# A change to a kernel

A Trainium2 kernel in raw Bass. Each change is traced through the code before it is run; then its result is given, and at the end why.

## The inputs

From the reference program:

~~~python
kernel_name = 'mk_metaformer_d1_conv_nchw768_r4_93a065'
~~~

The reference program's inputs, by name, type and shape:

~~~text
x: float32 [8, 192, 16, 16]
L0_conv_Wq: float32 [192, 192]
L0_conv_Wk: float32 [192, 192]
L0_conv_Wv: float32 [192, 192]
L0_conv_Wb: float32 [192, 12]
L0_conv_Wo: float32 [192, 192]
L0_ffn_gate_w: float32 [8, 192]
L0_ffn_gate_b: float32 [8]
L0_ffn_w_fc: float32 [8, 768, 192]
L0_ffn_b_fc: float32 [8, 768]
L0_ffn_w_proj: float32 [8, 192, 768]
L0_ffn_b_proj: float32 [8, 192]
~~~

## The kernel

This version passes the check below. Parts that the changes do not touch are left out, as marked.

~~~python
from contextlib import ExitStack
import concourse.bass as bass
from concourse import mybir
B, C, L = 8, 192, 256
TP = 128
NT = B * L // TP
H, D, CH = 12, 16, 16
NC = L // CH
HC = C // 2
KVW = 2 * H * D
QBW = H * D + H
E, HID = 8, 768
# ... lines 13 to 17 left out
NX = B * L // WIDE
TR0 = TB0 + E
TS0 = TR0 + TP
EB0 = TS0 + NT
IO0 = EB0 + E * E
DI0 = IO0 + TP
PI0 = DI0 + 2 * NT
DM0 = PI0 + 1
# ... lines 26 to 33 stand in the diff
def program(nc, x, consts, wqkvb, wo, gate, wfc, bias, wproj, out):
    f32, f16 = mybir.dt.float32, mybir.dt.float16
    ALU, ACT, AX = mybir.AluOpType, mybir.ActivationFunctionType, mybir.AxisListType
    ds = bass.ds
    ctx = ExitStack()
    with ctx:
        def sb(name, shape, dt=f32):
            return ctx.enter_context(nc.sbuf_tensor(name, shape, dt))
# ... lines 42 to 44 left out
        def sem(name):
            semaphores.append(held_by[0].enter_context(nc.semaphore(name)))
            return semaphores[-1]
        s_cst = sem("s_cst")
        def sem2(name):
            return [sem(f"{name}{u}") for u in range(2)]
# ... lines 51 to 53 left out
        d_n = dram("d_n", (NT, TP, C))
        d_mt = dram("d_mt", (NT, TP, C))
        d_pt = dram("d_pt", (NT, TP, 2 * C))
        d_q = dram("d_q", (NT, TP, C))
        d_x = dram("d_x", (TP, NT, 2 * C), f16)
        d_b = dram("d_b", (2, E * (HID + C)), f16)
# ... lines 60 to 72 left out
        woh = sb("woh", [HC, 2, C], f16)
        wol = sb("wol", [HC, 2, C], f16)
        ps = ctx.enter_context(nc.psum_tensor("ps", [128, 8, 512], f32))
        last_n = sb("last_n", [128, CH, LH, CH])
        last_m = sb("last_m", [128, CH, LH, CH])
        prod = sb("prod", [128, LH * CH * CH // 4])
        last_ld = ctx.enter_context(nc.semaphore("last_ld"))
# ... lines 80 to 105 stand in the diff
        s_bn, s_mv, s_sq, s_rs = sem("s_bn"), sem("s_mv"), sem("s_sq"), sem("s_rs")
        s_dv = sem("s_dv")
        s_eps = sem("s_eps")
        started = [0]
        def start_at_one(eng, end=None):
            end = len(semaphores) if end is None else end
            for s in semaphores[started[0]:end]:
                eng.sem_inc(s, ONE)
            started[0] = end
        def by_constant(eng, *values):
            for value in values:
                if not isinstance(value, int):
                    eng.compute_val(ONE + value)
            eng.wait_ge(s_cst, ONE + 16)
        def norm_statistics(chain, eps_done, lo, hi):
            me, mo = st_sb[:, lo:hi, 1], st_sb[:, lo:hi, 4]
            mn, ta, tb = mean[:, lo:hi], tmpa[:, lo:hi], tmpb[:, lo:hi]
            chain(nc.vector.tensor_tensor(mn, me, mo, ALU.add))
            chain(nc.vector.tensor_scalar(mn, mn, 0.5, None, ALU.mult))
            chain(nc.vector.tensor_tensor(ta, me, mn, ALU.subtract))
            chain(nc.vector.tensor_tensor(ta, ta, ta, ALU.mult))
            chain(nc.vector.tensor_tensor(tb, st_sb[:, lo:hi, 2], st_sb[:, lo:hi, 5], ALU.add))
            nc.vector.scalar_tensor_tensor(ta, tb, 1.0 / C, ta, ALU.mult, ALU.add).then_inc(eps_done, 1)
        with ExitStack() as mix:
            def sbm(name, shape, dt=f32):
                return mix.enter_context(nc.sbuf_tensor(name, shape, dt))
            tw = [sbm(f"tw{u}", [128, 2, C]) for u in range(2)]
            tTh = [sbm(f"tTh{u}", [HC, 2, 2, TP], f16) for u in range(2)]
            tTl = [sbm(f"tTl{u}", [HC, 2, 2, TP], f16) for u in range(2)]
            wqkvb_sb = sbm("wqkvb_sb", [HC, 2, KVW + QBW])
            wqh = sbm("wqh", [HC, 2, KVW + QBW], f16)
            wql = sbm("wql", [HC, 2, KVW + QBW], f16)
            kvw = [sbm(f"kvw{u}", [128, 2, H, 2 * D]) for u in range(2)]
            qw = [sbm(f"qw{u}", [128, 2, H, D]) for u in range(2)]
            qn = [sbm(f"qn{u}", [128, 2, H, 2 * D]) for u in range(2)]
            sqw = [sbm(f"sqw{u}", [128, 2, 2 * H, D]) for u in range(2)]
            ssw = [sbm(f"ssw{u}", [128, 2, 2 * H]) for u in range(2)]
            rnw = [sbm(f"rnw{u}", [128, 2, 2 * H]) for u in range(2)]
            kqT = [sbm(f"kqT{u}", [128, 3, 2, TP]) for u in range(2)]
            early_s = sbm("early_s", [1, 4])
# ... lines 146 to 153 stand in the diff
            sn_done = sem("sn_done")
            sq_done, ss_done, bt_done, rn_done, qn_in = (sem("sq_done"), sem("ss_done"), sem("bt_done"),
                                                         sem("rn_done"), sem("qn_in"))
            kn_done = sem("kn_done")
            kT_filled, qT_filled, kT_out, qT_out = (sem("kT_filled"), sem("qT_filled"), sem("kT_out"),
                                                    sem("qT_out"))
            g_done, g_out, nb_in, n_ready = sem2("g_done"), sem("g_out"), sem("nb_in"), sem2("n_ready")
            st_kv, st_n, st_pt, st_q = sem2("st_kv"), sem2("st_n"), sem2("st_pt"), sem2("st_q")
            pads = sem("pads")
            def first_use(b):
                return isinstance(b, int) and b < 2
            def batch_steps(eng, step, before_last_two=None):
                with eng.Fori(0, B // 2 - 1) as r:
                    step(2 * r, 0, r, 2)
                    step(2 * r + 1, 1, r, 2)
                if before_last_two:
                    before_last_two()
# ... lines 171 to 178 stand in the diff
                    start_at_one(sp)
                    for part, (lo, hi) in enumerate(PARTS):
                        sp.dma_start(x_sb[:, lo:hi, :], x.rearrange("p (t c) -> p t c", t=NT)[:, lo:hi, :])\
                            .then_inc(s_x[part], 16)
                        if part == 0:
                            sp.dma_start(wqkvb_sb[:, :, :], wqkvb.rearrange("p (a n) -> p a n", a=2)).then_inc(s_w, 16)
                            sp.dma_start(cst[:, :], consts).then_inc(s_cst, 16)
# ... lines 186 to 193 left out
                    def step(b, u, n, ahead):
                        if ahead:
                            store_kvq(b + 1, 1 - u, n + u)
                        for j in range(2):
                            by_constant(sp, b + 1)
                            sp.wait_ge(n_ready[j], ONE + b + 1)
                            sp.dma_start(d_n[ds(2 * b + j, 1), :, :].rearrange("t p c -> (t p) c"),
                                         nw[j][:, :, :, :].rearrange("p a r i -> p (a r i)")).then_inc(st_n[j], 16)
                            sp.dma_start(d_pt[ds(2 * b + j, 1), :, :].rearrange("t p c -> (t p) c"),
                                         ptw[j][:, :, :, :].rearrange("p a r i -> p (a r i)")).then_inc(st_pt[j], 16)
# ... lines 204 to 225 stand in the diff
                    nc.gpsimd.memset(eps_c[:, 1:2], 1e-5).then_inc(s_eps, 1)
                    for u in range(2):
# ... lines 228 to 237 stand in the diff
                                                tw[u][:, :, :], ALU.add).then_inc(t_added, 1)
                    def squares(b, u):
                        pool.wait_ge(kv_out, ONE + 2 * b + 2)
                        pool.wait_ge(qb_out, ONE + 2 * b + 2)
                        pool.wait_ge(ss_done, ONE + b)
                        nc.gpsimd.tensor_tensor(sqw[u][:, :, 0:H, :], kvw[u][:, :, :, 0:D],
                                                kvw[u][:, :, :, 0:D], ALU.mult).then_inc(sq_done, 1)
                        nc.gpsimd.tensor_tensor(sqw[u][:, :, H:2 * H, :], qw[u][:, :, :, :],
                                                qw[u][:, :, :, :], ALU.mult).then_inc(sq_done, 1)
                    def step(b, u, n, ahead):
                        if ahead == 2:
# ... lines 249 to 260 stand in the diff
                    def deviation(part):
                        lo, hi = PARTS[part]
                        act.wait_ge(s_mv, ONE + part + 1)
                        nc.scalar.activation(rstd[:, lo:hi], tmpa[:, lo:hi], ACT.Sqrt, bias=eps_c[:, 0:1])\
                            .then_inc(s_sq, 1)
                    nc.scalar.activation(early_s[:, 0:1], eps_c[0:1, 0:1], ACT.Sqrt)
                    act.wait_ge(s_w, ONE + 16)
# ... lines 268 to 299 left out
                    def step(b, u, n, ahead):
                        if ahead:
                            out_kvq(b + 1, 1 - u, n + u)
                        for j in range(2):
                            act.wait_ge(g_done[j], ONE + b)
                            for k, (filled, taken) in enumerate(((kT_filled, kT_out), (qT_filled, qT_out))):
                                act.wait_ge(filled, ONE + 2 * b + j + 1)
                                nc.scalar.activation(kqT[j][:, :, k, :],
                                                     ps[:, 1 - k, 0:3 * TP].rearrange("p (a n) -> p a n", a=3),
                                                     ACT.Copy).then_inc(taken, 1)
                        if ahead:
                            lengths(b + 1, 1 - u)
                        if ahead == 2:
                            out_tT(b + 2, u)
                        if ahead:
                            nc.scalar.activation(early_s[:, 2:3], eps_c[0:1, 0:1], ACT.Silu)
# ... lines 316 to 321 left out
                    batch_steps(act, step)
                @block.vector
                def _(dve):
                    count = [0]
                    def chain(ins):
                        count[0] += 1
                        ins.then_inc(s_dv, 1)
                        dve.wait_ge(s_dv, ONE + count[0])
                    def moments(part):
                        lo, hi = PARTS[part]
                        dve.wait_ge(s_x[part], ONE + 16)
                        for t in range(lo, hi):
# ... lines 334 to 336 left out
                        norm_statistics(chain, s_mv, lo, hi)
                    def inverse_deviation(part):
                        lo, hi = PARTS[part]
                        dve.wait_ge(s_sq, ONE + part + 1)
                        nc.vector.reciprocal(rstd[:, lo:hi], rstd[:, lo:hi]).then_inc(s_rs, 1)
# ... lines 342 to 344 left out
                    nc.vector.tensor_tensor(wql[:, :, :], wqkvb_sb[:, :, :], wqh[:, :, :], ALU.subtract).then_inc(wq_low, 1)
                    inverse_deviation(0)
                    dve.wait_ge(s_cst, ONE + 16)
                    def tokens(b, u):
# ... lines 349 to 351 left out
                        for j in range(2):
                            last = nc.vector.tensor_scalar(tw[u][:, j, :],
                                                           x_sb[:, ds(2 * b + j, 1), :].rearrange("p t c -> p (t c)"),
                                                           mean[:, ds(2 * b + j, 1)], rstd[:, ds(2 * b + j, 1)],
                                                           ALU.subtract, ALU.mult)
                        last.then_inc(t_ready, 1)
                    def low_t(b, u):
# ... lines 359 to 361 left out
                        nc.vector.tensor_tensor(tTl[u][:, :, :, :].rearrange("p a b n -> p (a b n)"), ps[0:HC, 0, :],
                                                tTh[u][:, :, :, :].rearrange("p a b n -> p (a b n)"), ALU.subtract)\
# ... lines 364 to 382 left out
                    def scores_out(b, j):
# ... lines 384 to 386 left out
                        dve.wait_ge(st_n[j], ONE + 16 * b)
# ... lines 388 to 395 left out
                        nc.vector.tensor_tensor(nw[j][:, :, :, :], gm[:, :, :, 0:CH], gm[:, :, :, CH:2 * CH], ALU.add)\
                            .then_inc(nb_in, 1)
                        dve.wait_ge(nb_in, ONE + 2 * b + j + 1)
                        nc.vector.tensor_tensor(
                            nw[j][:, :, :, :].rearrange("p a r i -> p (a r) i"),
                            nw[j][:, :, :, :].rearrange("p a r i -> p (a r) i"),
                            beta[:, ds(2 * b + j, 1), :].rearrange("p t h -> p (t h)").unsqueeze(2)
                            .broadcast_to([128, H, CH]), ALU.mult).then_inc(n_ready[j], 1)
                    def step(b, u, n, ahead):
                        if ahead == 2:
# ... lines 406 to 432 stand in the diff
                    moments(1)
                    sums(0, 0)
                    dve.wait_ge(pads, ONE + 2)
                    norm(0, 0)
                    low_t(1, 1)
                    inverse_deviation(1)
                    for b in range(B):
                        step(b, b % 2, b // 2, 2 if b + 2 < B else 1 if b + 1 < B else 0)
                @block.tensor
                def _(pe):
# ... lines 443 to 456 left out
                    def products(bank, j, u, first, width):
                        k = 0
                        for hf in range(2):
                            for ts, ws in ((tTh, wqh), (tTl, wqh), (tTh, wql)):
                                last = nc.tensor.matmul(ps[:, bank, 0:width], ts[u][:, j, hf, :],
                                                        ws[:, hf, first:first + width], start=(k == 0), stop=(k == 5))
# ... lines 463 to 471 left out
                    def step(b, u, n, ahead):
                        if ahead:
                            project(b + 1, 1 - u)
                        pe.wait_ge(kn_done, ONE + b + 1)
                        for j in range(2):
                            for k, (src, filled, taken) in enumerate(((kvw[u], kT_filled, kT_out),
                                                                      (qn[u], qT_filled, qT_out))):
                                pe.wait_ge(taken, ONE + 2 * b + j)
                                if j == 0 and k == 1:
                                    pe.wait_ge(tT_out, ONE + b + 1 + (ahead > 0))
                                for a in range(3):
                                    last = nc.tensor.transpose(
                                        ps[:, 1 - k, a * TP:(a + 1) * TP],
                                        src[:, j, 4 * a:4 * a + 4, :].rearrange("p h d -> p (h d)"), ident)
                                last.then_inc(filled, 1)
                        for j in range(2):
                            by_constant(pe, 2 * b + j + 1, 2 * b + j)
                            pe.wait_ge(kT_out, ONE + 2 * b + j + 1)
                            pe.wait_ge(qT_out, ONE + 2 * b + j + 1)
                            pe.wait_ge(g_out, ONE + 2 * b + j)
                            for a in range(3):
                                for g in range(4):
                                    for q in range(4):
                                        rows, cols = slice(32 * q, 32 * q + D), slice(32 * g, 32 * g + 32)
                                        last = nc.tensor.matmul(ps[cols, 4 + q, 64 * a:64 * a + 64],
                                                                kqT[j][rows, a, 0, cols], kqT[j][rows, a, :, cols],
                                                                start=True, stop=True)
                            last.then_inc(g_done[j], 1)
                            if j == 0 and ahead == 2:
                                token_transposes(b + 2, u)
# ... lines 502 to 505 left out
                    batch_steps(pe, step)
# ... lines 507 to 514 left out
        w_up = [sb(f"w_up{k}", [128, E, HID], f16) for k in range(5)]
        pjh = sb("pjh", [128, E, HB * C], f16)
        pjl = sb("pjl", [128, E, HB * C], f16)
        u32 = mybir.dt.uint32
        CK, CT, CP = 0, 1, 2
        take = sb("take", [128, ST], u32)
        give = sb("give", [128, ST], u32)
        bpw = sb("bpw", [2, E, C], f16)
        ones = sb("ones", [128, TP], f16)
        ident16 = sb("ident16", [128, TP], f16)
        xb = [sb(f"xb{u}", [66, WIDE], f16) for u in range(2)]
# ... lines 526 to 533 stand in the diff
        gtl = sb("gtl", [HC + 1, 2, E], f16)
        gts = sb("gts", [HC + 1, 2, E])
        bq = sb("bq", [64, E * (HID + C) // 64])
        bqh = sb("bqh", [64, E * (HID + C) // 64], f16)
        bql = sb("bql", [64, E * (HID + C) // 64], f16)
        tri = sb("tri", [128, TP], f16)
        st_x = [sem(f"st_x{u}") for u in range(4)]
        s_rt, ex_in, ex_done, s_bp = sem("s_rt"), sem("ex_in"), sem("ex_done"), sem("s_bp")
        tk_done, rk_done, hot, met_part = sem("tk_done"), sem("rk_done"), sem("hot"), sem("met_part")
        xw_done, x_t, xh_done, xl_done, sc_done, sc_out, r16_high, r16_done = (
            [sem(f"{name}{u}") for u in range(4)]
            for name in ("xw_done", "x_t", "xh_done", "xl_done", "sc_done", "sc_out", "r16_high", "r16_done"))
        xs_t, xs_in, xb_in, fc_done, hw_done, hh_done, hl_done, dn_done, yo_done = (
# ... lines 547 to 553 stand in the diff
                return scan.enter_context(nc.sbuf_tensor(name, shape, dt))
            def of(name):
                return ctx.enter_context(nc.semaphore(name))
            DEEP = 2
            mtc = [sbs(f"mtc{v}", [128, H, CH]) for v in range(DEEP)]
            kvt = [sbs(f"kvt{v}", [128, H, 2 * D]) for v in range(DEEP)]
            qt = [sbs(f"qt{v}", [128, H, D]) for v in range(DEEP)]
            pt = [sbs(f"pt{v}", [128, H, 2 * CH]) for v in range(DEEP)]
            mb = [sbs(f"mb{u}", [128, H, 2, CH]) for u in range(2)]
# ... lines 563 to 571 left out
            oTh = [sbs(f"oTh{u}", [HC, 2, TP], f16) for u in range(2)]
            oTl = [sbs(f"oTl{u}", [HC, 2, TP], f16) for u in range(2)]
            zero = sbs("zero", [32, 512], f16)
# ... lines 575 to 585 left out
            ws_done, u_done, ku_done, s_ready, o_done, ow_done, o_t, oh_done, ol_done, y_done, y_out, bn_done = (
                of("ws_done"), of("u_done"), of("ku_done"), of("s_ready"), of("o_done"), of("ow_done"), of("o_t"),
                of("oh_done"), of("ol_done"), of("y_done"), of("y_out"), of("bn_done"))
            state = ps[:, 0:4, 0:C]
            with nc.Block() as block:
                @block.sync
                def _(sp):
# ... lines 593 to 599 stand in the diff
                        sp.dma_start(mtc[c % DEEP][:, :, :].rearrange("p h i -> p (h i)"), d_mt[c, :, :])\
                            .then_inc(ld_m[c % DEEP], 16)
                    inverse_in(0)
                    for c in range(NC):
                        v = c % DEEP
                        if c == 6:
                            sp.wait_ge(last_inv, 2 * (CH - 1))
                            store_lanes(sp, last_m, QT - 1, last_st)
# ... lines 608 to 621 left out
                def _(pool):
# ... lines 623 to 632 left out
                    def spread(dst, src, done):
# ... lines 634 to 637 left out
                        last.then_inc(done, 1)
                    nc.gpsimd.memset(zero[:, :], 0.0).then_inc(zu, 1)
                    for c in range(NC):
# ... lines 641 to 645 left out
                        if c == 0:
# ... lines 647 to 649 left out
                            nc.gpsimd.tensor_tensor(wol[:, :, :], wo_sb[:, :, :], woh[:, :, :], ALU.subtract)\
                                .then_inc(wo_l, 1)
                        elif c % 2 == 1 and c >= 5:
                            expert_in((c - 1) // 2)
                    done = [0]
                    def chain(ins):
                        done[0] += 1
                        ins.then_inc(g_prep, 1)
                        pool.wait_ge(g_prep, done[0])
# ... lines 659 to 667 stand in the diff
                    chain(nc.gpsimd.tensor_copy(tile16[:, :], cst[:, DI0:DI0 + 2 * NT]))
                    chain(nc.gpsimd.tensor_scalar(bq[:, :], bq[:, :], WSCALE / 8, 8.0, ALU.mult, ALU.mult))
                    chain(nc.gpsimd.tensor_copy(bqh[:, :], bq[:, :]))
                    chain(nc.gpsimd.tensor_tensor(bql[:, :], bq[:, :], bqh[:, :], ALU.subtract))
                    chain(nc.gpsimd.tensor_copy(ident16[:, :], ident))
                    for u in range(2):
                        chain(nc.gpsimd.memset(xb[u][64:66, :], 1.0))
                @block.vector
                def _(dve):
                    def spread_m(c):
                        u, v = c % 2, c % DEEP
                        dve.wait_ge(ld_m[v], 16 * (c // DEEP + 1))
                        nc.vector.tensor_tensor(mtc[v][:, :, :], mtc[v][:, :, :],
                                                beta[:, c, :].unsqueeze(2).broadcast_to([128, H, CH]), ALU.mult)\
# ... lines 682 to 685 left out
                        nc.vector.tensor_tensor(
                            mb[u][:, :, :, :], mtc[v][:, :, :].unsqueeze(2).broadcast_to([128, H, 2, CH]),
                            cst[:, MP0:MP0 + 2].unsqueeze(1).unsqueeze(3).broadcast_to([128, H, 2, CH]), ALU.mult)\
                            .then_inc(mb_done, 1)
                    def expert_low(i):
                        e, w = i // 2, i // 2 % 2
                        if i % 2 == 0:
                            dve.wait_ge(fs_hi, 4 * e + 2)
                            nc.vector.scalar_tensor_tensor(w_up[3][:, e, :], fcs[w][:, 0:HID], WSCALE, w_up[0][:, e, :],
                                                           ALU.mult, ALU.subtract).then_inc(fs_lo, 1)
                        else:
                            dve.wait_ge(fs_hi, 4 * e + 4)
                            nc.vector.scalar_tensor_tensor(w_up[4][0:64, e, :], fcs[w][0:64, HID:2 * HID], WSCALE,
                                                           w_up[1][0:64, e, :], ALU.mult, ALU.subtract).then_inc(fs_lo, 1)
                            nc.vector.scalar_tensor_tensor(pjl[:, e, :], pjs[w][:, :], WSCALE, pjh[:, e, :],
                                                           ALU.mult, ALU.subtract).then_inc(fs_lo, 1)
                    def o_low(c):
# ... lines 703 to 705 left out
                        nc.vector.tensor_tensor(oTl[c % 2][:, :, :].rearrange("p a n -> p (a n)"), ps[0:HC, 7, 0:2 * TP],
                                                oTh[c % 2][:, :, :].rearrange("p a n -> p (a n)"), ALU.subtract)\
                            .then_inc(ol_done, 1)
                    def y_in(c):
                        dve.wait_ge(y_done, c + 1)
                        nc.vector.scalar_tensor_tensor(r_sb[:, c, :], ps[:, 7, 2 * TP:2 * TP + C], 1.0 / WSCALE, r_sb[:, c, :],
                                                       ALU.mult, ALU.add).then_inc(y_out, 1)
                        dve.wait_ge(y_out, c + 1)
                        nc.vector.bn_stats(st_sb[:, c, :], r_sb[:, c, :]).then_inc(bn_done, 1)
                    nc.vector.memset(s_sb[0][:, :, :, :], 0.0).then_inc(s_ready, 1)
# ... lines 716 to 723 stand in the diff
                        dve.wait_ge(ws_done, c + 1)
                        if c >= 2:
                            dve.wait_ge(o_done, c - 1)
                        nc.vector.tensor_tensor(uo[u][:, :], ub[u][:, :, :].rearrange("p h d -> p (h d)"), ps[:, 5, 0:C],
                                                ALU.subtract).then_inc(u_done, 1)
                        if c:
                            o_low(c - 1)
# ... lines 731 to 734 left out
                            if c:
                                dve.wait_ge(o_done, c)
                            nc.vector.tensor_tensor(
                                s_sb[1 - u][:, :, :, :], state.rearrange("p b (g n) -> p b g n", n=GW),
                                cst[:, HM0:HM0 + GW].unsqueeze(1).unsqueeze(1).broadcast_to([128, 4, HG, GW]), ALU.mult)\
                                .then_inc(s_ready, 1)
                        if c >= 2:
# ... lines 742 to 749 stand in the diff
                    y_in(NC - 1)
                    dve.wait_ge(fs_lo, 3 * E)
                    dve.wait_ge(bn_done, NC)
                    count = [0]
                    def chain(ins):
                        count[0] += 1
                        ins.then_inc(mv2, 1)
                        dve.wait_ge(mv2, count[0])
# ... lines 758 to 845 left out
                def _(pe):
                    def first(c):
# ... lines 848 to 853 left out
                    def w_and_u(c, u, n):
# ... lines 855 to 857 left out
                        if not first(c):
# ... lines 859 to 867 left out
                    def turn(src, done):
# ... lines 869 to 871 left out
                        last.then_inc(done, 1)
                    def turn_w(c, u, n):
                        pe.wait_ge(wx_done, c + 1)
                        if not first(c):
# ... lines 876 to 881 left out
                    def w_state(c, u, n):
                        pe.wait_ge(s_ready, c + 1)
                        pe.wait_ge(w_out, c + 1)
                        if not first(c):
# ... lines 886 to 922 left out
                    def turn_o(c, u, n):
                        pe.wait_ge(ow_done, c + 1)
                        if not first(c):
# ... lines 926 to 930 left out
                    def project(c, u, n):
                        pe.wait_ge(ol_done, c + 1)
                        if first(c):
# ... lines 934 to 945 left out
                    def step(c, u, n, more=True):
                        after = (c + 1, 1 - u, n + u)
                        former = (c - 1, 1 - u, n + u - 1)
                        w_state(c, u, n)
                        if more:
                            w_and_u(*after)
                        if not first(c):
                            turn_o(*former)
                        k_u(c, u, n)
                        output(c, u, n)
                        if more:
                            turn_w(*after)
                        if not first(c):
                            project(*former)
                        if more:
                            turn_q(*after)
# ... lines 962 to 964 left out
                    step(0, 0, 0)
                    step(1, 1, 0)
                    with pe.Fori(1, NC // 2 - 1) as r:
                        step(2 * r, 0, r)
                        step(2 * r + 1, 1, r)
                    step(NC - 2, 0, NC // 2 - 1)
                    step(NC - 1, 1, NC // 2 - 1, False)
# ... lines 972 to 974 left out
        def sbr(name, shape, dt=f32):
            return route.enter_context(nc.sbuf_tensor(name, shape, dt))
        in_tile = [sbr(f"in_tile{k}", [128, NT, TP], f16) for k in range(2)]
        of_tile = [sbr(f"of_tile{k}", [128, NT, 3, ST], f16) for k in range(2)]
        low = sbr("low", [128, NT], f16)
        high = sbr("high", [128, NT], f16)
        part_u = sbr("part_u", [128, NT], u32)
        met = sbr("met", [128, 3, ST])
        ans = sbr("ans", [128, ST])
# ... lines 984 to 989 stand in the diff
        taken = sbr("taken", [128, NT, E], f16)
        key = sbr("key", [128, NT, E])
        pos = sbr("pos", [128, NT, E])
        top = [sbr(f"top{k}", [128, NT]) for k in range(2)]
        kmax = sbr("kmax", [128, NT])
        load = sbr("load", [128, E])
        more = sbr("more", [128, E, NX])
        tiles = sbr("tiles", [128, E])
        before = sbr("before", [128, E, E])
        base = sbr("base", [128, E])
        ends = sbr("ends", [128, E])
        past = sbr("past", [1, SL, E - 1])
        owner_f = sbr("owner_f", [1, SL])
        slot_f = sbr("slot_f", [128, NT])
        slot = [sbr(f"slot{k}", [128, NT], u32) for k in range(2)]
        with nc.Block() as block:
            @block.sync
            def _(sp):
# ... lines 1008 to 1012 left out
                with sp.Fori(0, B // 2) as r:
# ... lines 1014 to 1022 left out
                for u in range(4):
                    sp.wait_ge(st_x[u], ONE + 16 * (B // 2))
            @block.vector
            def _(dve):
                with dve.Fori(0, B // 2) as r:
                    for u in range(4):
# ... lines 1029 to 1031 left out
                        nc.vector.tensor_scalar(xw[u][:, :],
                                                r_sb[:, ds(t, 1), :].rearrange("p t c -> p (t c)"),
                                                mean[:, ds(t, 1)], rstd[:, ds(t, 1)], ALU.subtract, ALU.mult)\
                            .then_inc(xw_done[u], 1)
                    for u in range(4):
                        dve.wait_ge(xh_done[u], ONE + r + 1)
                        nc.vector.tensor_tensor(xl[u][0:HC, :, :],
                                                ps[0:HC, u, 0:2 * TP].rearrange("p (h n) -> p h n", h=2),
                                                xh[u][0:HC, :, :], ALU.subtract).then_inc(xl_done[u], 1)
# ... lines 1041 to 1044 left out
                for u in range(4):
                    dve.wait_ge(sc_out[u], ONE + B // 2)
                count = [0]
                def chain(ins):
                    count[0] += 1
                    ins.then_inc(s_rt, 1)
                    dve.wait_ge(s_rt, ONE + count[0])
                def wide(ap):
                    return ap.unsqueeze(2).broadcast_to([128, NT, E])
                first = cst[:, TB0:TB0 + E].unsqueeze(1).broadcast_to([128, NT, E])
                for k in range(2):
                    chain(nc.vector.tensor_reduce(top[k][:, :], sc[:, :, :], AX.X, ALU.max))
                    chain(nc.vector.tensor_tensor(key[:, :, :], sc[:, :, :], wide(top[k][:, :]), ALU.is_equal))
                    chain(nc.vector.tensor_tensor(key[:, :, :], key[:, :, :], first, ALU.mult))
# ... lines 1059 to 1064 left out
                nc.vector.tensor_tensor(g2[:, :], top[1][:, :], top[0][:, :], ALU.subtract).then_inc(ex_in, 1)
# ... lines 1066 to 1107 left out
                chain(nc.vector.tensor_copy(met[:, :, :], ps[:, 6, 0:3 * ST].rearrange("p (a i) -> p a i", a=3)))
                chain(nc.vector.scalar_tensor_tensor(ans[:, :], met[:, CP, :], float(2 * NT), met[:, CT, :], ALU.mult, ALU.add))
                chain(nc.vector.tensor_copy(row_u[:, :], ans[:, :]))
                chain(nc.vector.tensor_scalar(take[:, :], row_u[:, :], 1, None, ALU.logical_shift_right))
                chain(nc.vector.tensor_scalar(free[:, :], met[:, CK, :], -1.0, 1.0, ALU.mult, ALU.add))
                chain(nc.vector.tensor_tensor(free[:, :], free[:, :], cst[:, DM0:DM0 + ST], ALU.mult))
                chain(nc.vector.tensor_tensor(ans[:, :], ans[:, :], free[:, :], ALU.add))
# ... lines 1115 to 1120 stand in the diff
                        pool.wait_ge(r16_high[u], ONE + r + 1)
                        nc.gpsimd.tensor_tensor(x16[u][:, C:2 * C], xw[u][:, :], x16[u][:, 0:C], ALU.subtract)\
                            .then_inc(r16_done[u], 1)
            @block.scalar
            def _(act):
                with act.Fori(0, B // 2) as r:
# ... lines 1127 to 1130 left out
                    for u in range(4):
                        t = 4 * r + u
                        act.wait_ge(x_t[u], ONE + r + 1)
                        act.wait_ge(sc_done[u], ONE + r)
                        nc.scalar.activation(xh[u][0:HC, :, :],
                                             ps[0:HC, u, 0:2 * TP].rearrange("p (h n) -> p h n", h=2), ACT.Copy)\
                            .then_inc(xh_done[u], 1)
                act.wait_ge(ex_in, ONE + 1)
# ... lines 1139 to 1144 stand in the diff
                        pe.wait_ge(xl_done[u], ONE + r)
                        for hf in range(2):
                            last = nc.tensor.transpose(ps[0:HC, u, hf * TP:(hf + 1) * TP],
                                                       xw[u][:, hf * HC:(hf + 1) * HC], ident)
                        last.then_inc(x_t[u], 1)
                    for u in range(4):
                        pe.wait_ge(xl_done[u], ONE + r + 1)
                        pe.wait_ge(sc_out[u], ONE + r)
                        k = 0
                        for hf in range(2):
                            for xs, gs in ((xh, gth), (xh, gtl), (xl, gth)):
# ... lines 1156 to 1179 left out
        row = [sb(f"row{u}", [128, 2, 2 * C], f16) for u in range(RB)]
        xs = [sb(f"xs{u}", [128, 3 * WIDE], f16) for u in range(2)]
# ... lines 1182 to 1184 left out
        hh = [sb(f"hh{u}", [128, NP, PAIR], f16) for u in range(2)]
        hl = [sb(f"hl{u}", [128, NP, PAIR], f16) for u in range(2)]
        turned = ps[:, 7, :].bitcast(f16)
# ... lines 1188 to 1191 left out
        def expert_rows(eng, i):
            if i < 2:
                for u in range(YB):
                    eng.wait_ge(s_ysc[u], 32 * ((SL - 1 - u) // YB + 1))
            at = i * PT % HT
            eng.dma_start(ya[i * PT // HT][:, at:at + PT, :, :],
                          d_y[0:2 * NT * TP, :].rearrange("(p t k) c -> p t k c", t=NT, k=2)[:, i * PT:(i + 1) * PT, :, :])\
                .then_inc(ya_ld[i], 16)
        with nc.Block() as block:
# ... lines 1201 to 1280 left out
            def _(dve):
# ... lines 1282 to 1288 left out
                for s in range(SL):
                    u = s % 2
                    for i in range(NP):
# ... lines 1292 to 1296 left out
                        nc.vector.tensor_tensor(hl[u][:, i, :], hw[u][:, i, :], hh[u][:, i, :], ALU.subtract)\
# ... lines 1298 to 1305 left out
                for i in range(NT // PT):
                    dve.wait_ge(ya_ld[i], ONE + 16)
                    for k, g in enumerate((g1, g2)):
                        dve.wait_ge(s_add, ONE + 2 * i + k)
# ... lines 1310 to 1312 left out
                        last.then_inc(s_add, 1)
# ... lines 1314 to 1333 left out
            def _(sp):
                for i in range(0, NT // PT, 2):
                    expert_rows(sp, i)
                for i in range(NT // PT):
                    sp.wait_ge(s_add, ONE + 2 * i + 2)
                    sp.dma_start(out.rearrange("p (t c) -> p t c", t=NT)[:, i * PT:(i + 1) * PT, :],
                                 r_sb[:, i * PT:(i + 1) * PT, :]).then_inc(s_out, 16)
                sp.wait_ge(s_out, ONE + 16 * NT // PT)
def constants():
    import numpy as np
    p = np.arange(128)
    i, par = p % CH, p // CH % 2
    col = np.arange(2 * CH)
    same = par[:, None] == (col // CH)[None]
    t = np.zeros((128, CW), np.float32)
    t[:, ID0:ID0 + 128] = np.eye(128)
    t[:, MS0:MS0 + 32] = same & ((col % CH)[None] < i[:, None])
    t[:, MU0:MU0 + 32] = same & ((col % CH)[None] >= i[:, None])
# ... lines 1352 to 1363 left out
def kernel(**inputs):
# ... lines 1365 to 1378 left out
    tokens = a["x"].reshape(B, C, NC, CH).transpose(2, 0, 3, 1).reshape(NT, TP, C)
# ... lines 1380 to 1397 left out
    o = r.results[0]["out"].reshape(B, CH, NT, C).transpose(0, 3, 2, 1)
    return np.ascontiguousarray(o).reshape(B, C, 16, 16)
~~~

## The check

Each version is built for the chip and then run in the instruction-level simulator with its race detector on. The run must end, and the outputs must be finite and agree with the reference within bounds. A version can fail by a data race, a semaphore race, a deadlock, NaN or inf, wrong values, a read of memory that it has not written, or a refusal by the build. The simulator fills memory that was never written with NaN and refuses most reads of bytes that still belong to an earlier tile.

## Change 1, to the kernel above

~~~diff
--- before.py
+++ after.py
@@ -26,8 +26,9 @@
 HM0 = DM0 + ST
 CW = HM0 + C // 3
 PT = 4
-QT, HS = 4, 4
-INVERSE = ((0, 0, 3, 5, 7), (7, 9, 11, 13, 15))
+QT, HS = 2, 2
+LP = 128 // HS
+INVERSE = {4: (0, 4), 5: (4, 8), 6: (8, 12), 7: (12, 15)}
 LH = H // HS
 ONE = 1
 WSCALE = 64.0
@@ -80,26 +81,26 @@
         last_inv = ctx.enter_context(nc.semaphore("last_inv"))
         def load_lanes(eng, lanes, q, done):
             for g in range(HS):
-                eng.dma_start(lanes[32 * g:32 * g + 32, :, :, :].rearrange("p i h j -> p i (h j)"),
-                              d_n[4 * q:4 * q + 4, :, :].rearrange("t (c i) w -> (t c) i w", i=CH)
+                eng.dma_start(lanes[LP * g:LP * g + LP, :, :, :].rearrange("p i h j -> p i (h j)"),
+                              d_n[8 * q:8 * q + 8, :, :].rearrange("t (c i) w -> (t c) i w", i=CH)
                               [:, :, g * LH * CH:(g + 1) * LH * CH]).then_inc(done, 16)
         def store_lanes(eng, lanes, q, done):
             for g in range(HS):
-                eng.dma_start(d_mt[4 * q:4 * q + 4, :, :].rearrange("t (c i) w -> (t c) i w", i=CH)
+                eng.dma_start(d_mt[8 * q:8 * q + 8, :, :].rearrange("t (c i) w -> (t c) i w", i=CH)
                               [:, :, g * LH * CH:(g + 1) * LH * CH],
-                              lanes[32 * g:32 * g + 32, :, :, :].rearrange("p i h j -> p i (h j)")).then_inc(done, 16)
-        def eliminate(eng, lane_n, lane_m, m, done, first):
+                              lanes[LP * g:LP * g + LP, :, :, :].rearrange("p i h j -> p i (h j)")).then_inc(done, 16)
+        def eliminate(eng, math, lane_n, lane_m, m, done, first):
             rows, w = CH - 1 - m, m + 1
             pr = prod[:, 0:rows * LH * w].rearrange("p (i h j) -> p i h j", i=rows, h=LH)
             below = lane_m[:, 0:w, :, m + 1:CH].rearrange("p j h i -> p i h j")
             if first + 2 * m > ONE:
                 eng.wait_ge(done, first + 2 * m)
-            nc.vector.tensor_tensor(
+            math.tensor_tensor(
                 pr, lane_n[:, m + 1:CH, :, m].unsqueeze(3).broadcast_to([128, rows, LH, w]),
                 lane_m[:, 0:w, :, m].rearrange("p j h -> p h j").unsqueeze(1).broadcast_to([128, rows, LH, w]),
                 ALU.mult).then_inc(done, 1)
             eng.wait_ge(done, first + 2 * m + 1)
-            nc.vector.tensor_tensor(below, below, pr, ALU.subtract).then_inc(done, 1)
+            math.tensor_tensor(below, below, pr, ALU.subtract).then_inc(done, 1)
         held_by[0] = early
         PARTS = ((0, 4), (4, NT))
         s_x, s_w, s_wo = sem2("s_x"), sem("s_w"), sem("s_wo")
@@ -146,8 +147,8 @@
             gm = sbm("gm", [128, 3, 4, 2 * CH])
             nw = [sbm(f"nw{u}", [128, 3, 4, CH]) for u in range(2)]
             ptw = [sbm(f"ptw{u}", [128, 3, 4, 2 * CH]) for u in range(2)]
-            lane_n = [sbm(f"lane_n{q}", [128, CH, LH, CH]) for q in range(QT - 1)] + [last_n]
-            lane_m = [sbm(f"lane_m{q}", [128, CH, LH, CH]) for q in range(QT - 1)] + [last_m]
+            lane_n = sbm("lane_n", [128, CH, LH, CH])
+            lane_m = sbm("lane_m", [128, CH, LH, CH])
             t_ready, t_added, tT_filled, tT_out = sem("t_ready"), sem("t_added"), sem("tT_filled"), sem("tT_out")
             tT_high, wq_high, wq_low = sem("tT_high"), sem("wq_high"), sem("wq_low")
             kv_done, qb_done, kv_out, qb_out = sem("kv_done"), sem("qb_done"), sem("kv_out"), sem("qb_out")
@@ -171,8 +172,7 @@
                 step(B - 2, 0, B // 2 - 1, 1)
                 step(B - 1, 1, B // 2 - 1, 0)
             s_inv = sem("s_inv")
-            ln_ld = [sem(f"ln_ld{q}") for q in range(QT - 1)]
-            st_m = [sem(f"st_m{q}") for q in range(QT - 1)]
+            ln_ld, st_m = sem("ln_ld"), sem("st_m")
             with nc.Block() as block:
                 @block.sync
                 def _(sp):
@@ -204,22 +204,22 @@
                     store_kvq(0, 0, 0)
                     for b in range(B):
                         step(b, b % 2, b // 2, 2 if b + 2 < B else 1 if b + 1 < B else 0)
-                        if b % 2:
-                            q = b // 2
+                        if b == 3:
                             for j in range(2):
                                 sp.wait_ge(st_n[j], ONE + 16 * (b + 1))
-                            load_lanes(sp, lane_n[q], q, ln_ld[q] if q < QT - 1 else last_ld)
-                            if q:
-                                sp.wait_ge(s_inv, ONE + 2 * (CH - 1) * q)
-                                store_lanes(sp, lane_m[q - 1], q - 1, st_m[q - 1])
+                            load_lanes(sp, lane_n, 0, ln_ld)
+                        if b == 6:
+                            sp.wait_ge(s_inv, ONE + 2 * (CH - 1))
+                            store_lanes(sp, lane_m, 0, st_m)
+                    for j in range(2):
+                        sp.wait_ge(st_n[j], ONE + 16 * B)
+                    load_lanes(sp, last_n, 1, last_ld)
                     sp.wait_ge(s_wo, ONE + 16)
                     for u in range(2):
                         sp.wait_ge(st_kv[u], ONE + 16 * (B // 2))
                         sp.wait_ge(st_pt[u], ONE + 16 * B)
                         sp.wait_ge(st_q[u], ONE + 16 * (B // 2))
-                    for q in range(QT - 1):
-                        sp.wait_ge(st_m[q], ONE + 16 * HS)
-                        sp.wait_ge(st_m[q], ONE + 16)
+                    sp.wait_ge(st_m, ONE + 16 * HS)
                 @block.gpsimd
                 def _(pool):
                     nc.gpsimd.memset(eps_c[:, 0:1], 1e-6).then_inc(s_eps, 1)
@@ -228,10 +228,11 @@
                         nc.gpsimd.memset(qn[u][:, :, :, :], 0.0).then_inc(pads, 1)
                     pool.wait_ge(pads, ONE + 2)
                     def unit_lanes(q):
-                        nc.gpsimd.memset(lane_m[q][:, :, :, :], 0.0).then_inc(pads, 1)
+                        lanes = (lane_m, last_m)[q]
+                        nc.gpsimd.memset(lanes[:, :, :, :], 0.0).then_inc(pads, 1)
                         pool.wait_ge(pads, ONE + 2 + (CH + 1) * q + 1)
                         for j in range(CH):
-                            nc.gpsimd.memset(lane_m[q][:, j, :, j], 1.0).then_inc(pads, 1)
+                            nc.gpsimd.memset(lanes[:, j, :, j], 1.0).then_inc(pads, 1)
                     def residual(b, u):
                         pool.wait_ge(t_ready, ONE + b + 1)
                         nc.gpsimd.tensor_tensor(r_sb[:, ds(2 * b, 2), :], x_sb[:, ds(2 * b, 2), :],
@@ -249,12 +250,24 @@
                             residual(b + 2, u)
                         if ahead:
                             squares(b + 1, 1 - u)
+                    def inverse(b):
+                        lo, hi = INVERSE[b]
+                        if lo == 0:
+                            pool.wait_ge(pads, ONE + 2 + CH + 1)
+                            pool.wait_ge(ln_ld, ONE + 16 * HS)
+                        for m in range(lo, hi):
+                            eliminate(pool, nc.gpsimd, lane_n, lane_m, m, s_inv, ONE)
                     residual(0, 0)
                     residual(1, 1)
                     squares(0, 0)
                     for q in range(QT):
                         unit_lanes(q)
-                    batch_steps(pool, step)
+                    with pool.Fori(0, B // 4) as r:
+                        step(2 * r, 0, r, 2)
+                        step(2 * r + 1, 1, r, 2)
+                    for b in range(B // 2, B):
+                        step(b, b % 2, b // 2, 2 if b + 2 < B else 1 if b + 1 < B else 0)
+                        inverse(b)
                 @block.scalar
                 def _(act):
                     act.wait_ge(s_eps, ONE + 2)
@@ -406,27 +419,13 @@
                             tokens(b + 2, u)
                         if ahead:
                             sums(b + 1, 1 - u)
-                        inverse(b, 0)
                         dve.wait_ge(bt_done, ONE + b + 1)
                         scores_out(b, 0)
-                        inverse(b, 1)
                         if ahead == 2:
                             low_t(b + 2, u)
                         if ahead:
                             norm(b + 1, 1 - u)
-                        inverse(b, 2)
                         scores_out(b, 1)
-                        inverse(b, 3)
-                    def inverse(b, place):
-                        q = b // 2 - 1
-                        if q < 0:
-                            return
-                        lo, hi = INVERSE[b % 2][place:place + 2]
-                        if lo == 0 and hi:
-                            dve.wait_ge(pads, ONE + 2 + (CH + 1) * (q + 1))
-                            dve.wait_ge(ln_ld[q], ONE + 16 * HS)
-                        for m in range(lo, hi):
-                            eliminate(dve, lane_n[q], lane_m[q], m, s_inv, ONE + 2 * (CH - 1) * q)
                     tokens(0, 0)
                     tokens(1, 1)
                     low_t(0, 0)
@@ -526,8 +525,6 @@
         g1 = sb("g1", [128, NT])
         g2 = sb("g2", [128, NT])
         owner = sb("owner", [1, SL], mybir.dt.int32)
-        xh = [sb(f"xh{u}", [HC + 1, 2, TP], f16) for u in range(4)]
-        xl = [sb(f"xl{u}", [HC + 1, 2, TP], f16) for u in range(4)]
         count16 = sb("count16", [128, TP], f16)
         tile16 = sb("tile16", [128, 2 * NT], f16)
         gth = sb("gth", [HC + 1, 2, E], f16)
@@ -547,7 +544,7 @@
             sem("xs_t"), sem("xs_in"), sem("xb_in"), sem("fc_done"), sem("hw_done"), sem("hh_done"), sem("hl_done"), sem("dn_done"),
             sem("yo_done"))
         ya_ld = [sem(f"ya_ld{i}") for i in range(NT // PT)]
-        s_add, s_out = sem("s_add"), sem("s_out")
+        s_add, s_out, one_rows = sem("s_add"), sem("s_out"), sem("one_rows")
         HG, GW = 3, C // 3
         with ExitStack() as scan:
             def sbs(name, shape, dt=f32):
@@ -593,7 +590,7 @@
                     sp.dma_start(gts[:, :, :], gate.rearrange("p (a n) -> p a n", a=2)).then_inc(s_gt, 16)
                     sp.dma_start(bq[:, :], bias).then_inc(s_gt, 16)
                     def inverse_in(c):
-                        if c == 4 * (QT - 1):
+                        if c == NT // 2:
                             sp.wait_ge(last_st, 16 * HS)
                         if c >= DEEP:
                             sp.wait_ge(mb_done, c - DEEP + 1)
@@ -659,9 +656,6 @@
                     pool.wait_ge(s_gt, 32)
                     chain(nc.gpsimd.tensor_copy(gth[:, :, :], gts[:, :, :]))
                     chain(nc.gpsimd.tensor_tensor(gtl[:, :, :], gts[:, :, :], gth[:, :, :], ALU.subtract))
-                    for u in range(4):
-                        chain(nc.gpsimd.memset(xh[u][HC:HC + 1, :, :], 1.0))
-                        chain(nc.gpsimd.memset(xl[u][HC:HC + 1, :, :], 0.0))
                     chain(nc.gpsimd.memset(ones[:, :], 1.0))
                     chain(nc.gpsimd.tensor_copy(tri[:, :], cst[:, TR0:TR0 + TP]))
                     chain(nc.gpsimd.tensor_copy(count16[:, :], cst[:, IO0:IO0 + TP]))
@@ -716,8 +710,8 @@
                     spread_m(0)
                     spread_m(1)
                     dve.wait_ge(last_ld, 16 * HS)
-                    for m in range(5):
-                        eliminate(dve, last_n, last_m, m, last_inv, 0)
+                    for m in range(6):
+                        eliminate(dve, nc.vector, last_n, last_m, m, last_inv, 0)
                     for c in range(NC):
                         u = c % 2
                         dve.wait_ge(ub_done, c + 1)
@@ -742,8 +736,8 @@
                             expert_low(c - 2)
                         if c:
                             y_in(c - 1)
-                        for m in range(min(5 + 2 * c, CH - 1), min(7 + 2 * c, CH - 1)):
-                            eliminate(dve, last_n, last_m, m, last_inv, 0)
+                        for m in range(min(6 + 2 * c, CH - 1), min(8 + 2 * c, CH - 1)):
+                            eliminate(dve, nc.vector, last_n, last_m, m, last_inv, 0)
                     o_low(NC - 1)
                     expert_low(NC - 2)
                     expert_low(NC - 1)
@@ -984,6 +978,8 @@
         row_u = sbr("row_u", [128, ST], u32)
         free = sbr("free", [128, ST])
         x16 = [sbr(f"x16{u}", [128, 2 * C], f16) for u in range(4)]
+        xh = [sbr(f"xh{u}", [HC + 1, 2, TP], f16) for u in range(4)]
+        xl = [sbr(f"xl{u}", [HC + 1, 2, TP], f16) for u in range(4)]
         xw = [sbr(f"xw{u}", [128, C]) for u in range(4)]
         sc = sbr("sc", [128, NT, E])
         sel = [sbr(f"sel{k}", [128, NT, E]) for k in range(2)]
@@ -1115,6 +1111,10 @@
                 chain(nc.vector.tensor_copy(give[:, :], ans[:, :]))
             @block.gpsimd
             def _(pool):
+                for u in range(4):
+                    nc.gpsimd.memset(xh[u][HC:HC + 1, :, :], 1.0).then_inc(one_rows, 1)
+                    nc.gpsimd.memset(xl[u][HC:HC + 1, :, :], 0.0).then_inc(one_rows, 1)
+                pool.wait_ge(one_rows, ONE + 8)
                 with pool.Fori(0, B // 2) as r:
                     for u in range(4):
                         by_constant(pool, r + 1)
@@ -1139,6 +1139,7 @@
                 nc.scalar.activation(g2[:, :], g2[:, :], ACT.Exp).then_inc(ex_done, 1)
             @block.tensor
             def _(pe):
+                pe.wait_ge(one_rows, ONE + 8)
                 with pe.Fori(0, B // 2) as r:
                     for u in range(4):
                         pe.wait_ge(xw_done[u], ONE + r + 1)
~~~

### Trace

1. The hunks, in order.
- H1: `QT, HS = 2, 2`, `LP = 64`, `INVERSE` a dict; `LH` goes from 3 to 6, so `last_n`, `last_m`, `prod` double.
- H2: `load_lanes`/`store_lanes` use `LP` partitions and 8 tiles of `d_n`/`d_mt`; `eliminate` takes a `math` engine.
- H3: one `lane_n`, one `lane_m`.
- H4: single `ln_ld`, `st_m`.
- H5: SP loads at b = 3, stores at b = 6, loads `last_n` after the loop; waits on `st_n`, `s_inv`, `st_m`.
- H6: `unit_lanes` over `lane_m`, `last_m`; `pads`.
- H7: `inverse(b)` on GpSimd after `step(b)` for b = 4..7; a `Fori` covers b = 0..3.
- H8: `inverse` removed from the DVE step.
- H9, H12, H14: `xh`, `xl` move from `sb` to `sbr`; their memsets leave the scan block.
- H10, H15, H16: semaphore `one_rows`; memsets in the routing block; Pool and PE wait on it.
- H11: `inverse_in` waits on `last_st` at c = 8.
- H13: DVE eliminate ranges shift by one.

2. Shapes (H1, H2). `d_n[8q:8q+8]` as `(t c) i w` has 8·8 = 64 rows, matching `LP` = 64 partitions; the column slice is `LH*CH` = 96 wide, two slices make 192. `prod` holds 6·256/4 = 384 elements; `rows * LH * w` peaks at m = 7 with 8·6·8 = 384. It fits exactly.

3. Space. Each lane tile goes from 3072 to 6144 bytes per partition. Mix scope: six tiles of 3072 become two of 6144, less by 6144. Outer scope: `last_n`, `last_m` grow by 6144 together, `prod` by 768. `xh`, `xl` are 8·512 = 4096 bytes and leave the scan phase, so scan grows by 2816 and routing by 6912. The total cannot be formed because allocations are left out.

4. `pads` (H6, H7). Two `qn` memsets give ONE+2. `unit_lanes(0)` waits for ONE+3, then 16 diagonal memsets give ONE+19. `unit_lanes(1)` waits for ONE+2+17+1 = ONE+20 and ends at ONE+36. Can the wait for ONE+20 be met early? Only 18 increments plus the zeroing memset's own exist before it, so it needs all of them. `inverse(4)` waits for ONE+19, issued after the ONE+20 wait has already passed, so `lane_m` is complete. `last_m` is first read in the scan block, as before.

5. Eliminate on GpSimd (H2, H7). Operands `prod`, `lane_n`, `lane_m` are SBUF, fp32, start partition 0; no PSUM is touched. With `first` = ONE = 1: m = 0 skips the first wait (1 > 1 is false), the product increments `s_inv` to 2, the wait for 2 passes, the subtraction gives 3. m = 1 waits for 3, then 4. m = 14 waits for 29 and 30 and ends at 31 = ONE+30. Every pair sharing `prod` or `lane_m` has a wait between, which the Trainium skill, GPSIMD Engine Reference, requires since consecutive Pool instructions are no barrier. The ranges (0,4), (4,8), (8,12), (12,15) cover m = 0..14. `lane_n` is read after `ln_ld` ≥ ONE+32, the sum of two DMAs of 16.

6. Pool loop. `Fori(0, 2)` runs b = 0..3 with ahead 2; the Python loop runs b = 4, 5 with ahead 2, b = 6 with 1, b = 7 with 0. This is the same sequence that `batch_steps` gave.

7. The load at b = 3 (H5). `st_n[j]` ≥ ONE+64 covers tiles 0..7 of `d_n`. SP reaches it after `n_ready[j]` ≥ ONE+4. Pool's `inverse(4)` comes after its `step(4)`, which issues `residual(6)` and `squares(5)`. Behind DVE's `sums(4)`, `n_ready[j]` ≥ ONE+4 needs `squares(4)`, issued in Pool's `step(3)`, so the load is issued without anything behind `inverse(4)`.

8. The store at b = 6: is there a cycle? SP blocks on `s_inv` ≥ ONE+30 after its `step(6)` and before `step(7)`. That value needs `inverse(7)`. Pool's `step(7)` has ahead 0 and issues nothing; `step(6)` issues `squares(7, 1)`, waiting on `kv_out`, `qb_out` ≥ ONE+16 and `ss_done` ≥ ONE+7. `kv_out` reaches ONE+16 through ACT's `out_kvq(7)` in its `step(6)`. The waits of `out_kvq` are left out. Whatever SP supplies to it precedes the block point: `store_kvq(7)` is issued in SP's `step(6)`, and SP's `step(7)` issues only the `d_n`, `d_pt` stores of batch 7. The DVE wait `st_n[j]` ≥ ONE+16·7 in `scores_out(7, j)` needs stores of b ≤ 6, already issued. So Pool finishes and SP is released; the stores of batch 7 are merely late. `nw[j]` and `ptw[j]` are not rewritten after batch 7.

9. End of the SP body. `st_n[j]` ≥ ONE+128 covers tiles 8..15, then `load_lanes(sp, last_n, 1, last_ld)` gives 32, matching `dve.wait_ge(last_ld, 16 * HS)`. `st_m` ≥ ONE+32 completes the stores of `d_mt[0:8]` before the block ends. `ln_ld`, `st_m` are made by `sem` before `start_at_one(sp)`.

10. Removed DVE waits (H8). They were on `pads`, `ln_ld` and `s_inv`, and guarded lane tiles and `prod`, which DVE no longer touches in this block. `dve.wait_ge(pads, ONE + 2)` for `qn` remains and is exact because Pool itself waits for ONE+2 before further increments. DVE uses `prod` next in the scan block; SP's wait on `s_inv` ≥ ONE+30 has by then seen Pool's last access complete.

11. Scan ranges (H13). Before the loop m = 0..5; c = 0 gives 6, 7; c = 3 gives 12, 13; c = 4 gives range(14, 15); c = 5 gives range(15, 15), empty. Total 15 steps, `last_inv` ends at 30, matching SP's wait at c = 6. With `first` = 0, m = 1 waits for 2, as before.

12. `inverse_in` (H11). `store_lanes(sp, last_m, QT - 1, last_st)` writes `d_mt[8:16]`, first read by `inverse_in(8)`, which waits for `last_st` ≥ 32. Is that wait ahead of the store in SP's order? The call inside the loop is left out. `inverse_in(0)` stands alone before the loop and `DEEP` = 2, so the lookahead is one or two: `inverse_in(8)` falls at c = 7, or at c = 6 in lines after the printed store, which heads the iteration. Does DVE reach c = 4 while SP has only issued c ≤ 5? SP has by then issued the loads of chunks up to 5 and `inverse_in` up to at least 6; DVE's c = 4 with `spread_m` two ahead needs `mtc` for chunk 6 at most. No cycle appears in the printed lines.

13. `xh`, `xl` (H9, H12, H14–16). Row 96 is written by eight memsets, start partition 96 as before; rows 0..95 by ACT and DVE before PE's reads (`xh_done`, `xl_done`). PE waits for ONE+8, the total of all increments. The rows are disjoint from the ACT and DVE writes. Does `one_rows` start at ONE? It is made by `sem` beside `s_add`, `s_out`, which are waited with ONE; the later `start_at_one` call is left out, and its default end covers the whole list. The Pool chain's `done` counter adapts to eight fewer entries; other waiters on `g_prep`, if any, are left out.

14. Weighing. No fault follows from the printed lines. The open risks are SBUF space in later phases (up to 6912 bytes more), an outside count on `g_prep`, and the lookahead around `inverse_in(8)`. The riskiest new access is SP's store of `lane_m` at b = 6, closed by `sp.wait_ge(s_inv, ONE + 2 * (CH - 1))`, which Pool can satisfy without SP's `step(7)`. The forecast is a pass.

Verdict before the run: it passes the check (chance of passing: 66 in 100).

### Result

The version passed the check. It also gave the right result on a Trainium2 chip.

## Why change 1 passed

A near version failed with a data race:

~~~text
RaceCondition: Serialization hazard (Pool instruction with Q7 core 0 writing SBUF partitions 96-111 then Pool instruction with Q7 core 6 writing SBUF partitions 96-111): the earlier instruction is Pool instruction #192 and engine Pool is only synchronized with Pool instructions through #184 when the current instruction issues; two Q7 cores both reading, or both writing, the same 16 SBUF partitions at the same time can corrupt data and hang the Pool engine (seen on trn2 hardware). Make the Pool engine wait for the earlier instruction's completion before it issues the current one.
Earlier instruction:
[cut]
~~~

From that version to this one:

~~~diff
--- before.py
+++ after.py
@@ -1115,4 +1115,5 @@
                     nc.gpsimd.memset(xh[u][HC:HC + 1, :, :], 1.0).then_inc(one_rows, 1)
                     nc.gpsimd.memset(xl[u][HC:HC + 1, :, :], 0.0).then_inc(one_rows, 1)
+                pool.wait_ge(one_rows, ONE + 8)
                 with pool.Fori(0, B // 2) as r:
                     for u in range(4):
~~~

The weakest place is Pool's queue in the routing block. Eight one-partition memsets of `xh[u][HC:HC + 1]` and `xl[u][HC:HC + 1]` (partition 96) are followed by the 128-partition `tensor_tensor` into `x16[u][:, C:2 * C]`. The line `pool.wait_ge(one_rows, ONE + 8)` holds that instruction until all eight memsets have completed. In the earlier kernel the memsets stood inside `chain`, which waited on `g_prep` after each one.

The near version lacks only that wait. Its message has Pool synchronized through #184 and the earlier instruction at #192, a gap of eight that matches the memsets. The pair is cut, so it is likely the last memset against the first `x16` write. The printed waits between them, on `s_cst` and `r16_high[u]`, are not signalled by the memsets.

The deciding rule comes from the message: two Q7 cores must not write the same 16 partitions at once. It names partitions, not bytes, and the likely pair are different tensors. The Trainium skill, GPSIMD Engine Reference, says consecutive Pool instructions are no barrier. No chip run of the near version is shown (not run).

The trace in hindsight. The pass was forecast without examining the closest risk. Step 13 checked the memsets against PE, ACT and DVE, never against Pool's next instruction, and leaned on "start partition 96 as before". Step 14 named the `lane_m` store as riskiest instead. Steps 5 and 8 carried the rest soundly, except that step 5 overstates the skill: the skill requires that wait only where a different Q7 core wrote the partitions, and the `eliminate` operands start at partition 0 and span all 128, so each core meets only its own rows.

Step 4 is false in "Only 18 increments": 2 + 1 + 16 = 19 precede the zeroing memset, whose own makes 20. Its conclusion stands.

Steps 3, 8, 12 and 13 rested on left-out lines; step 12 guessed the lookahead. The pass settles SBUF space, the `g_prep` count, the start value of `one_rows` and the order around `inverse_in(8)`.

To carry over. When GpSimd instructions on a partial partition range move out of a waiting `chain` into a new block, check that Pool itself waits for their completion before its next instruction in which a different Q7 core writes the same 16-partition group, even in another tensor. A wait by the consumer engine does not order Pool against itself.
